# A change to a kernel

A Trainium2 kernel in raw Bass. Each change is traced through the code before it is run; then its result is given, and at the end why.

## The kernel

This version passes the check below.

~~~python
import concourse.bass as bass
from concourse import mybir
from contextlib import ExitStack
def flamingo_gated_block(nc, x_d, ctx_d, gx_d, gf_d, wg_d, wu_d, wd_d, didx_d, out_d):
    nc.disable_value_cache = True
    f32, f16, bf16, i32 = mybir.dt.float32, mybir.dt.float16, mybir.dt.bfloat16, mybir.dt.int32
    ALU = mybir.AluOpType
    ACT = mybir.ActivationFunctionType
    AX = mybir.AxisListType
    B, S, D = x_d.shape
    SK = ctx_d.shape[1]
    I = wg_d.shape[0]
    P = 128
    H = 16
    HD = D // H
    SCALE = HD ** -0.5
    MASKED = -10000.0
    QT = S // P
    NG, GH = 4, 4
    NEAR = SK - S
    NF = 9
    FL = NEAR // NF
    NT = NF + QT
    KT = [(FL * t, FL) for t in range(NF)] + [(NEAR + P * i, P) for i in range(QT)]
    ST = 3 * HD + 1
    IT = I // P
    DC = D // P
    GC = 4
    CW = I // GC
    FP8_MAX = 448.0
    EXP_BITS = 0x7F800000
    MIN_EXP, ROUND = 2.0 ** -6, 1.5 * 2.0 ** 20
    NEG = -1.0e30
    EPS = 1e-5
    VW = 2 * HD + 1
    LAG = 3
    MAX_AT = 14
    UNITS = GH * NT
    CH = 52
    on_dve = [n % 4 == 1 for n in range(NG * UNITS)]
    low_at = [sum(on_dve[m] == on_dve[n] for m in range(n + 1)) for n in range(NG * UNITS)]
    DVE_LOW = sum(on_dve)
    POOL_LOW = NG * UNITS - DVE_LOW
    assert NF * FL == NEAR and IT * P == I
    chunks = []
    for hh in range(GH):
        for qt in range(QT):
            end = NEAR + P * (qt + 1)
            for c in range((end + 511) // 512):
                chunks.append((hh, qt, c, 512 * c, min(512 * c + 512, end)))
    assert len(chunks) == CH
    with ExitStack() as ctx:
        def sb(name, shape, dt=f32):
            return ctx.enter_context(nc.sbuf_tensor(name, shape, dt))
        def sem(name):
            return ctx.enter_context(nc.semaphore(name))
        idf = sb("idf", [P, P])
        idh = sb("idh", [P, P], f16)
        idb = sb("idb", [P, P], bf16)
        onesf = sb("onesf", [P, P])
        later = sb("later", [P, P])
        maskT = sb("maskT", [P, P], bf16)
        floor = sb("floor", [P, GH, QT])
        count = sb("count", [P, QT])
        cneg = sb("cneg", [P, 1])
        half = sb("half", [P, QT])
        gates = sb("gates", [1, 2])
        tg = sb("tg", [P, 2])
        idx = sb("idx", [P, IT], i32)
        wgu = sb("wgu", [P, DC, 2 * I], bf16)
        wdn = sb("wdn", [P, IT, D], bf16)
        wsb = sb("wsb", [P, 2 * I])
        wdb = sb("wdb", [P, D])
        xs = sb("xs", [P, QT, D])
        ctxt = sb("ctxt", [P, NT, D])
        vst = sb("vst", [P, NT, H, VW], f16)
        kTh = sb("kTh", [P, NG, SK], f16)
        kTl = sb("kTl", [P, NG, SK], f16)
        qTh = sb("qTh", [P, NG, S], f16)
        qTl = sb("qTl", [P, NG, S], f16)
        kst = [sb(f"kst{i}", [ST, GH, SK], f16) for i in range(2)]
        qst = [sb(f"qst{i}", [ST, GH, S], f16) for i in range(2)]
        suf = sb("suf", [P, QT, D])
        NP, NL = 6, 4
        pr = sb("pr", [P, NP, S])
        prh = pr[:, :, :].bitcast(bf16).rearrange("p n (s two) -> p n s two", two=2)[:, :, :, 1]
        prl = sb("prl", [P, NL, S], f16)
        oT = sb("oT", [VW, S])
        stat = sb("stat", [P, QT, 6])
        mv = sb("mv", [P, QT, 2])
        ve = sb("ve", [P, QT])
        rstd = sb("rstd", [P, QT])
        mch = sb("mch", [P, GH, QT, 4])
        mg = sb("mg", [P, GH, QT])
        m16 = sb("m16", [P, 2, GH, QT], f16)
        mrow = sb("mrow", [GH, 2, S], f16)
        w = sb("w", [P, 2, GH, QT])
        cmb = sb("cmb", [P, 2, QT, HD])
        den = sb("den", [P, 3, QT])
        qtT = prl[:, 0:3, :].bitcast(bf16).rearrange("p a b -> p (a b)")[:, 0:IT * P].rearrange("p (c n) -> p c n", c=IT)
        qxT = sb("qxT", [P, DC, P], bf16)
        sc = sb("sc", [P, 8])
        flat = ctxt[:, :, :].rearrange("p t d -> p (t d)")
        t_g, t_u, t_v, t_m = (flat[:, i * I:(i + 1) * I] for i in range(4))
        t_q = flat[:, 4 * I:4 * I + I // 2].bitcast(bf16)
        wring = [flat[:, i * D:(i + 1) * D] for i in range(2)]
        wdt = t_u[:, 0:I]
        diag = flat[:, 4 * I + I // 2:4 * I + I // 2 + P]
        ps = ctx.enter_context(nc.psum_tensor("ps", [P, 8, 512], f32))
        def bank16(n, dt):
            return ps[:, n, :].bitcast(dt)
        consts, gin, idx_in = sem("consts"), sem("gin"), sem("idx_in")
        gate_mm, gate_th = sem("gate_mm"), sem("gate_th")
        wrow_in = [sem("wrow_in0"), sem("wrow_in1")]
        wdn_in, wq_ready, wT_mm, wT_sb, wrow_used = (sem(n) for n in ("wdn_in", "wq_ready", "wT_mm", "wT_sb", "wrow_used"))
        dve_s = sem("dve_s")
        x_in, ctx_in = sem("x_in"), sem("ctx_in")
        var_ready, rstd_ready = sem("var_ready"), sem("rstd_ready")
        xl_ready, tp_mm, hi_done, lo_done = sem("xl_ready"), sem("tp_mm"), sem("hi_done"), sem("lo_done")
        vh_done, low_pool, low_dve = sem("vh_done"), sem("low_pool"), sem("low_dve")
        vst_done, suf_mm, suf_done = sem("vst_done"), sem("suf_mm"), sem("suf_done")
        stk = [sem("stk0"), sem("stk1")]
        mx_mm, mx_red, m_ready, mT_mm, mrow_ready = (sem(n) for n in ("mx_mm", "mx_red", "m_ready", "mT_mm", "mrow_ready"))
        mrow_in = [sem("mrow_in0"), sem("mrow_in1")]
        w_done, qk_mm, ex_done, pv_done = sem("w_done"), sem("qk_mm"), sem("ex_done"), sem("pv_done")
        o_ev, o_tr, o_done = sem("o_ev"), sem("o_tr"), sem("o_done")
        qx_ready, qxT_mm, qxT_sb = sem("qx_ready"), sem("qxT_mm"), sem("qxT_sb")
        gu_mm, g_sc, th_done, gu_used = sem("gu_mm"), sem("g_sc"), sem("th_done"), sem("gu_used")
        qt_ready, qtT_mm, qtT_sb, dn_mm = sem("qt_ready"), sem("qtT_mm"), sem("qtT_sb"), sem("dn_mm")
        y_done, out_st = sem("y_done"), sem("out_st")
        NTP = QT + NT
        STK = 6 * GH * 16
        XT = QT * 16
        NJ = 2 * IT + DC
        block = ctx.enter_context(nc.Block())
        def put_shift(sp, b, g):
            sp.wait_ge(mrow_ready, b * NG + g + 1)
            for hh in range(GH):
                sp.dma_start(qst[g % 2][ST - 1:ST, hh, :], mrow[hh:hh + 1, g % 2, :]).then_inc(mrow_in[g % 2], 16)
        def put_stacks(sp, b, g):
            if g >= 2:
                sp.wait_ge(pv_done, b * NG * UNITS + (g - 1) * UNITS)
            for part, (kp, qp) in enumerate(((kTh, qTh), (kTl, qTh), (kTh, qTl))):
                to = slice(HD * part, HD * part + HD)
                for r in range(GH):
                    rows = slice(HD * r, HD * r + HD)
                    sp.dma_start(kst[g % 2][to, r, :], kp[rows, g, :]).then_inc(stk[g % 2], 16)
                    sp.dma_start(qst[g % 2][to, r, :], qp[rows, g, :]).then_inc(stk[g % 2], 16)
        @block.sync
        def _(sp):
            sp.dma_start(idx[:, :], didx_d.rearrange("(p t) -> p t", t=IT)).then_inc(idx_in, 16)
            sp.dma_start(gates[0:1, 0:1], gx_d.rearrange("(a n) -> a n", a=1)).then_inc(gin, 16)
            sp.dma_start(gates[0:1, 1:2], gf_d.rearrange("(a n) -> a n", a=1)).then_inc(gin, 16)
            for o in range(DC):
                sp.wait_ge(wrow_used, 2 * IT + o)
                sp.dma_start(wdt, wd_d[o * P:(o + 1) * P, :]).then_inc(wdn_in, 16)
            sp.wait_ge(wT_sb, NJ)
            with sp.Fori(0, B) as b:
                sp.dma_start(xs[:, :, :], x_d[b].rearrange("(t p) d -> p t d", p=P)).then_inc(x_in, 16)
                sp.dma_start(ctxt[0:FL, 0:NF, :], ctx_d[b, 0:NEAR, :].rearrange("(t p) d -> p t d", p=FL)).then_inc(ctx_in, 16)
                sp.dma_start(ctxt[:, NF:NT, :], ctx_d[b, NEAR:SK, :].rearrange("(t p) d -> p t d", p=P)).then_inc(ctx_in, 16)
                sp.wait_ge(hi_done, b * NTP + NTP)
                sp.wait_ge(lo_done, b * NTP + NTP)
                put_stacks(sp, b, 0)
                put_stacks(sp, b, 1)
                put_shift(sp, b, 0)
                put_shift(sp, b, 1)
                for g in range(2, NG):
                    put_stacks(sp, b, g)
                    put_shift(sp, b, g)
                for qt in range(QT):
                    sp.wait_ge(y_done, b * QT + qt + 1)
                    sp.dma_start(out_d[b, qt * P:(qt + 1) * P, :], xs[:, qt, :]).then_inc(out_st, 16)
                sp.wait_ge(out_st, b * XT + XT)
                sp.nop(nofuse=True)
        @block.gpsimd
        def _(pool):
            nc.gpsimd.memset(idf[:, :], 0.0).then_inc(consts, 1)
            pool.wait_ge(consts, 1)
            nc.gpsimd.memset(onesf[:, :], 1.0).then_inc(consts, 1)
            pool.wait_ge(consts, 2)
            nc.gpsimd.memset(maskT[:, :], 0.0).then_inc(consts, 1)
            pool.wait_ge(consts, 3)
            nc.gpsimd.memset(floor[:, :, :], MASKED / SCALE).then_inc(consts, 1)
            pool.wait_ge(consts, 4)
            nc.gpsimd.memset(cneg[:, :], MASKED).then_inc(consts, 1)
            pool.wait_ge(consts, 5)
            nc.gpsimd.memset(half[:, :], -0.5).then_inc(consts, 1)
            pool.wait_ge(consts, 6)
            nc.gpsimd.memset(vst[:, :, :, 2 * HD:VW], 1.0).then_inc(consts, 1)
            pool.wait_ge(consts, 7)
            nc.gpsimd.memset(kst[0][ST - 1:ST, :, :], 1.0).then_inc(consts, 1)
            pool.wait_ge(consts, 8)
            nc.gpsimd.memset(kst[1][ST - 1:ST, :, :], 1.0).then_inc(consts, 1)
            pool.wait_ge(consts, 9)
            nc.gpsimd.memset(mch[:, :, :, :], -3.0e38).then_inc(consts, 1)
            pool.wait_ge(consts, 10)
            nc.gpsimd.iota(count[:, :], [[-P, QT]], base=S - 1, channel_multiplier=-1,
                           allow_small_or_imprecise_dtypes=True).then_inc(consts, 1)
            pool.wait_ge(consts, 11)
            nc.gpsimd.affine_select(out=idf[:, :], in_=idf[:, :], compare_op=ALU.not_equal, fill=1.0, base=0,
                                    pattern=[[-1, P]], channel_multiplier=1).then_inc(consts, 1)
            pool.wait_ge(consts, 12)
            nc.gpsimd.affine_select(out=maskT[:, :], in_=maskT[:, :], compare_op=ALU.is_ge, fill=NEG, base=0,
                                    pattern=[[1, P]], channel_multiplier=-1).then_inc(consts, 1)
            pool.wait_ge(consts, 13)
            nc.gpsimd.affine_select(out=later[:, :], in_=onesf[:, :], compare_op=ALU.is_gt, fill=0.0, base=0,
                                    pattern=[[-1, P]], channel_multiplier=1).then_inc(consts, 1)
            pool.wait_ge(consts, 14)
            nc.gpsimd.affine_select(out=floor[:, :, :], in_=floor[:, :, :], compare_op=ALU.is_gt, fill=-3.0e38,
                                    base=S - 1, pattern=[[0, GH], [-P, QT]], channel_multiplier=-1).then_inc(consts, 1)
            pool.wait_ge(consts, 15)
            nc.gpsimd.tensor_copy(idh[:, :], idf[:, :]).then_inc(consts, 1)
            pool.wait_ge(consts, 16)
            nc.gpsimd.tensor_copy(idb[:, :], idf[:, :]).then_inc(consts, 1)
            pool.wait_ge(consts, 17)
            pool.wait_ge(idx_in, 16)
            for j in range(2 * IT):
                if j >= 2:
                    pool.wait_ge(wrow_used, j - 1)
                nc.gpsimd.indirect_dma_start(
                    out=wring[j % 2], out_offset=None, in_=(wg_d if j % 2 == 0 else wu_d)[:, :],
                    in_offset=bass.IndirectOffsetOnAxis(ap=idx[:, j // 2:j // 2 + 1], axis=0)).then_inc(wrow_in[j % 2], 16)
            with pool.Fori(0, B) as b:
                pool.wait_ge(var_ready, 2 * b + 1)
                nc.gpsimd.tensor_tensor(rstd[:, :], ve[:, :], half[:, :], ALU.pow).then_inc(rstd_ready, 1)
                for t, (k0, kn) in enumerate(KT):
                    pool.wait_ge(vh_done, b * NT + t + 1)
                    nc.gpsimd.tensor_tensor(vst[0:kn, t, :, HD:2 * HD],
                                            ctxt[0:kn, t, :].rearrange("p (h d) -> p h d", h=H),
                                            vst[0:kn, t, :, 0:HD], ALU.subtract).then_inc(vst_done, 1)
                for n in range(NG * UNITS):
                    if on_dve[n]:
                        continue
                    t = n % NT
                    q0 = max(0, t - NF) * P
                    kn = KT[t][1]
                    if n >= NL:
                        pool.wait_ge(pv_done, b * NG * UNITS + n - NL + 1)
                    pool.wait_ge(ex_done, b * NG * UNITS + n + 1)
                    nc.gpsimd.tensor_tensor(prl[0:kn, n % NL, q0:S], pr[0:kn, n % NP, q0:S], prh[0:kn, n % NP, q0:S],
                                            ALU.subtract).then_inc(low_pool, 1)
                pool.wait_ge(var_ready, 2 * b + 2)
                nc.gpsimd.tensor_tensor(rstd[:, :], ve[:, :], half[:, :], ALU.pow).then_inc(rstd_ready, 1)
        def act_shift(act, b, g):
            act.wait_ge(m_ready, b * NG + g + 1)
            nc.scalar.activation(w[:, g % 2, :, :], m16[:, g % 2, :, :], ACT.Exp, bias=cneg[:, 0:1],
                                 scale=SCALE).then_inc(w_done, 1)
            act.wait_ge(mT_mm, b * NG + g + 1)
            if g >= 2:
                act.wait_ge(mrow_in[g % 2], b * 2 * GH * 16 + (g // 2) * GH * 16)
            nc.scalar.copy(mrow[:, g % 2, :], bank16(7, f16)[0:GH, 0:S]).then_inc(mrow_ready, 1)
        def act_out(act, b, h):
            act.wait_ge(pv_done, b * NG * UNITS + (h + 1) * NT)
            if h >= 1:
                act.wait_ge(o_tr, b * H + h)
            nc.scalar.copy(oT[:, :], ps[0:VW, 2 + h % 2, :]).then_inc(o_ev, 1)
        @block.scalar
        def _(act):
            act.wait_ge(consts, 17)
            act.wait_ge(gate_mm, 1)
            nc.scalar.activation(tg[:, :], ps[:, 3, 0:2], ACT.Tanh).then_inc(gate_th, 1)
            for j in range(NJ):
                act.wait_ge(wT_mm, j + 1)
                if j < 2 * IT:
                    t, c0 = j // 2, (j % 2) * I
                    nc.scalar.copy(wgu[:, :, c0 + t * P:c0 + (t + 1) * P],
                                   bank16(6, bf16)[:, 0:D].rearrange("p (c n) -> p c n", c=DC))
                    nc.scalar.copy(wsb[:, c0 + t * P:c0 + (t + 1) * P], ps[:, 4, 0:P]).then_inc(wT_sb, 1)
                else:
                    o = j - 2 * IT
                    nc.scalar.copy(wdn[:, 0:8, o * P:(o + 1) * P],
                                   bank16(6, bf16).rearrange("p (c n) -> p c n", c=8))
                    nc.scalar.copy(wdn[:, 8:IT, o * P:(o + 1) * P],
                                   bank16(7, bf16)[:, 0:(IT - 8) * P].rearrange("p (c n) -> p c n", n=P))
                    nc.scalar.copy(wdb[:, o * P:(o + 1) * P], ps[:, 4, 0:P]).then_inc(wT_sb, 1)
            with act.Fori(0, B) as b:
                for i in range(NTP):
                    act.wait_ge(tp_mm, b * NTP + i + 1)
                    src = ps[:, 6 + i % 2, :].rearrange("p (g n) -> p g n", g=NG)
                    if i < QT:
                        nc.scalar.copy(qTh[:, :, i * P:(i + 1) * P], src).then_inc(hi_done, 1)
                    else:
                        k0, kn = KT[i - QT]
                        nc.scalar.copy(kTh[:, :, k0:k0 + kn], src[:, :, 0:kn]).then_inc(hi_done, 1)
                for t, (k0, kn) in enumerate(KT):
                    nc.scalar.copy(vst[0:kn, t, :, 0:HD],
                                   ctxt[0:kn, t, :].rearrange("p (h d) -> p h d", h=H)).then_inc(vh_done, 1)
                for qt in range(QT):
                    act.wait_ge(suf_mm, b * QT + qt + 1)
                    nc.scalar.copy(suf[:, qt, :], ps[:, 2 + qt % 2, :]).then_inc(suf_done, 1)
                act_shift(act, b, 0)
                for g in range(NG):
                    for u in range(UNITS):
                        hh, t = divmod(u, NT)
                        q0 = max(0, t - NF) * P
                        kn = KT[t][1]
                        n = g * UNITS + u
                        act.wait_ge(qk_mm, b * NG * UNITS + n + 1)
                        if n >= NP:
                            act.wait_ge(pv_done, b * NG * UNITS + n - NP + 1)
                        nc.scalar.activation(pr[0:kn, n % NP, q0:S], ps[0:kn, n % 2, q0:S], ACT.Exp,
                                             scale=SCALE).then_inc(ex_done, 1)
                        if u == MAX_AT + CH // 2 + 2 and g + 1 < NG:
                            act_shift(act, b, g + 1)
                        if t == LAG and n >= NT:
                            act_out(act, b, g * GH + hh - 1)
                act_out(act, b, H - 1)
                for qt in range(QT):
                    act.wait_ge(qxT_mm, b * QT + qt + 1)
                    nc.scalar.copy(qxT[:, :, :], bank16(6, bf16)[:, 0:D].rearrange("p (c n) -> p c n", c=DC)).then_inc(qxT_sb, 1)
                    for c in range(GC):
                        n = qt * GC + c
                        act.wait_ge(g_sc, b * QT * GC + n + 1)
                        nc.scalar.activation(t_v[:, c * CW:(c + 1) * CW], t_g[:, c * CW:(c + 1) * CW], ACT.Tanh,
                                             scale=0.5).then_inc(th_done, 1)
                    act.wait_ge(qtT_mm, b * QT + qt + 1)
                    nc.scalar.copy(qtT[:, 0:8, :], bank16(6, bf16).rearrange("p (c n) -> p c n", c=8))
                    nc.scalar.copy(qtT[:, 8:IT, :],
                                   bank16(7, bf16)[:, 0:(IT - 8) * P].rearrange("p (c n) -> p c n", n=P)).then_inc(qtT_sb, 1)
        def max_chunk(pe, b, g, j):
            hh, qt, c, k0, k1 = chunks[j]
            n = g * CH + j
            if j == 0:
                pe.wait_ge(stk[g % 2], b * 2 * STK + (g // 2 + 1) * STK)
            if n >= 2:
                pe.wait_ge(mx_red, b * NG * CH + n - 1)
            bank = 4 + n % 2
            d0 = NEAR + P * qt
            lo, hi = max(k0, d0), min(k1, d0 + P)
            last = nc.tensor.matmul(ps[:, bank, 0:k1 - k0], qst[g % 2][0:ST - 1, hh, qt * P:(qt + 1) * P],
                                    kst[g % 2][0:ST - 1, hh, k0:k1], start=True, stop=(hi <= lo))
            if hi > lo:
                last = nc.tensor.matmul(ps[:, bank, lo - k0:hi - k0], maskT[:, :], idb[:, lo - d0:hi - d0],
                                        start=False, stop=True)
            last.then_inc(mx_mm, 1)
        def shift_rows(pe, b, g):
            pe.wait_ge(m_ready, b * NG + g + 1)
            for qt in range(QT):
                last = nc.tensor.transpose(bank16(7, f16)[0:GH, qt * P:(qt + 1) * P], m16[:, g % 2, :, qt], idh[:, :])
            last.then_inc(mT_mm, 1)
        def score_unit(pe, b, g, u):
            hh, t = divmod(u, NT)
            k0, kn = KT[t]
            n = g * UNITS + u
            q0 = max(0, t - NF) * P
            if n >= 2:
                pe.wait_ge(ex_done, b * NG * UNITS + n - 1)
            last = nc.tensor.matmul(ps[0:kn, n % 2, q0:S], kst[g % 2][:, hh, k0:k0 + kn], qst[g % 2][:, hh, q0:S],
                                    start=True, stop=(t < NF))
            if t >= NF:
                last = nc.tensor.matmul(ps[:, n % 2, q0:q0 + P], idb[:, :], maskT[:, :], start=False, stop=True)
            last.then_inc(qk_mm, 1)
        def value_unit(pe, b, g, u):
            hh, t = divmod(u, NT)
            kn = KT[t][1]
            n = g * UNITS + u
            h = g * GH + hh
            q0 = max(0, t - NF) * P
            if t == 0 and h >= 2:
                pe.wait_ge(o_ev, b * H + h - 1)
            if on_dve[n]:
                pe.wait_ge(low_dve, b * DVE_LOW + low_at[n])
            else:
                pe.wait_ge(low_pool, b * POOL_LOW + low_at[n])
            for part, exps in enumerate((prh[0:kn, n % NP, q0:S], prl[0:kn, n % NL, q0:S])):
                last = nc.tensor.matmul(ps[0:VW, 2 + h % 2, q0:S], vst[0:kn, t, h, :], exps,
                                        start=(t == 0 and part == 0), stop=(t == NT - 1 and part == 1))
            last.then_inc(pv_done, 1)
        def turn_out(pe, b, h):
            pe.wait_ge(o_ev, b * H + h + 1)
            if h >= 1:
                pe.wait_ge(o_done, b * H + h)
            pe.nop(nofuse=True)
            for qt in range(QT):
                last = nc.tensor.transpose(ps[:, 6, qt * VW:(qt + 1) * VW],
                                           oT[:, qt * P:(qt + 1) * P], idf[0:VW, 0:VW])
            last.then_inc(o_tr, 1)
        def ffn_tile(pe, b, qt):
            pe.wait_ge(qx_ready, b * QT + qt + 1)
            for c in range(DC):
                last = nc.tensor.transpose(bank16(6, bf16)[:, c * P:(c + 1) * P], t_q[:, c * P:(c + 1) * P], idb[:, :])
            last.then_inc(qxT_mm, 1)
            pe.wait_ge(qxT_sb, b * QT + qt + 1)
            for c in range(GC):
                n = qt * GC + c
                if n >= 2:
                    pe.wait_ge(gu_used, b * QT * GC + n - 1)
                for side in range(2):
                    for k in range(DC):
                        last = nc.tensor.matmul(ps[:, 2 * (n % 2) + side, 0:CW], qxT[:, k, :],
                                                wgu[:, k, side * I + c * CW:side * I + (c + 1) * CW],
                                                start=(k == 0), stop=(k == DC - 1))
                last.then_inc(gu_mm, 1)
            pe.wait_ge(qt_ready, b * QT + qt + 1)
            for c in range(IT):
                last = nc.tensor.transpose(bank16(6 + c // 8, bf16)[:, (c % 8) * P:(c % 8 + 1) * P],
                                           t_q[:, c * P:(c + 1) * P], idb[:, :])
            last.then_inc(qtT_mm, 1)
            pe.wait_ge(qtT_sb, b * QT + qt + 1)
            if qt >= 1:
                pe.wait_ge(y_done, b * QT + qt)
            for c in range(IT):
                last = nc.tensor.matmul(ps[:, 4, :], qtT[:, c, :], wdn[:, c, :], start=(c == 0), stop=(c == IT - 1))
            last.then_inc(dn_mm, 1)
        @block.tensor
        def _(pe):
            pe.wait_ge(consts, 17)
            pe.wait_ge(gin, 32)
            nc.tensor.matmul(ps[:, 3, 0:2], onesf[0:1, :], gates[0:1, :], start=True, stop=True).then_inc(gate_mm, 1)
            for j in range(NJ):
                pe.wait_ge(wq_ready, j + 1)
                if j >= 1:
                    pe.wait_ge(wT_sb, j)
                quant = (t_q[:, 0:D].rearrange("p (c n) -> p c n", c=DC) if j < 2 * IT
                         else t_q.rearrange("p (n c) -> p c n", c=IT))
                for c in range(DC if j < 2 * IT else IT):
                    nc.tensor.transpose(bank16(6 + c // 8, bf16)[:, (c % 8) * P:(c % 8 + 1) * P],
                                        quant[:, c, :], idb[:, :])
                nc.tensor.matmul(ps[:, 4, 0:P], onesf[:, :], diag, start=True, stop=True).then_inc(wT_mm, 1)
            with pe.Fori(0, B) as b:
                for i in range(NTP):
                    if i < QT:
                        pe.wait_ge(xl_ready, b * QT + i + 1)
                        src, kn = pr[:, i % 2, :], P
                    else:
                        if i == QT:
                            pe.wait_ge(ctx_in, b * 32 + 32)
                        kn = KT[i - QT][1]
                        src = ctxt[0:kn, i - QT, :]
                    if i >= 2:
                        pe.wait_ge(lo_done, b * NTP + i - 1)
                    for g in range(NG):
                        last = nc.tensor.transpose(ps[:, 6 + i % 2, g * P:g * P + kn], src[:, g * P:(g + 1) * P],
                                                   idf[0:kn, 0:kn])
                    last.then_inc(tp_mm, 1)
                for qt in range(QT):
                    if qt >= 2:
                        pe.wait_ge(suf_done, b * QT + qt - 1)
                    for i in range(qt, QT):
                        last = nc.tensor.matmul(ps[:, 2 + qt % 2, :], (later if i == qt else onesf)[:, :],
                                                ctxt[:, NF + i, :], start=(i == qt), stop=(i == QT - 1))
                    last.then_inc(suf_mm, 1)
                pe.wait_ge(suf_done, b * QT + QT)
                pe.wait_ge(vst_done, b * NT + NT)
                for j in range(CH):
                    max_chunk(pe, b, 0, j)
                shift_rows(pe, b, 0)
                for g in range(NG):
                    pe.wait_ge(mrow_in[g % 2], b * 2 * GH * 16 + (g // 2 + 1) * GH * 16)
                    for u in range(UNITS + LAG):
                        if u < UNITS:
                            score_unit(pe, b, g, u)
                            if g + 1 < NG and 0 <= u - MAX_AT < CH // 2:
                                max_chunk(pe, b, g + 1, 2 * (u - MAX_AT))
                                max_chunk(pe, b, g + 1, 2 * (u - MAX_AT) + 1)
                            if g + 1 < NG and u == MAX_AT + CH // 2 + 2:
                                shift_rows(pe, b, g + 1)
                        if u >= LAG:
                            value_unit(pe, b, g, u - LAG)
                        if u < UNITS and u % NT == LAG + 3 and g * GH + u // NT >= 1:
                            turn_out(pe, b, g * GH + u // NT - 1)
                turn_out(pe, b, H - 1)
                for qt in range(QT):
                    ffn_tile(pe, b, qt)
        class Steps:
            def __init__(self, dve, base):
                self.dve, self.base, self.n = dve, base, 0
            def step(self, ins):
                ins.then_inc(dve_s, 1)
                self.n += 1
                return ins
            def settle(self):
                self.dve.wait_ge(dve_s, self.base + self.n)
        def round_fp8(s, out, v, m):
            s.settle()
            s.step(nc.vector.tensor_scalar(m.bitcast(i32), v.bitcast(i32), EXP_BITS, None, ALU.bitwise_and))
            s.settle()
            s.step(nc.vector.tensor_scalar(m, m, MIN_EXP, ROUND, ALU.max, ALU.mult))
            s.settle()
            s.step(nc.vector.tensor_tensor(v, v, m, ALU.add))
            s.settle()
            return nc.vector.tensor_tensor(out, v, m, ALU.subtract)
        BATCH_STEPS = 2 * 2 * QT + 2 * NG + 8 * H + 20 * QT
        def norm_stats(dve, s, b, which):
            for qt in range(QT):
                s.step(nc.vector.bn_stats(stat[:, qt, :], xs[:, qt, :]))
            s.settle()
            dve.nop(nofuse=True)
            for qt in range(QT):
                s.step(nc.vector.bn_aggr(mv[:, qt, :], stat[:, qt, :]))
            s.settle()
            nc.vector.tensor_scalar(ve[:, :], mv[:, :, 1], EPS, None, ALU.add).then_inc(var_ready, 1)
            dve.wait_ge(rstd_ready, 2 * b + which + 1)
        def max_reduce(dve, s, b, g, j):
            hh, qt, c, k0, k1 = chunks[j]
            n = g * CH + j
            dve.wait_ge(mx_mm, b * NG * CH + n + 1)
            nc.vector.tensor_reduce(mch[:, hh, qt, c:c + 1], ps[:, 4 + n % 2, 0:k1 - k0], AX.X, ALU.max).then_inc(mx_red, 1)
        def low_part(dve, b, n):
            t = n % NT
            q0, kn = max(0, t - NF) * P, KT[t][1]
            if n >= NL:
                dve.wait_ge(pv_done, b * NG * UNITS + n - NL + 1)
            dve.wait_ge(ex_done, b * NG * UNITS + n + 1)
            nc.vector.tensor_tensor(prl[0:kn, n % NL, q0:S], pr[0:kn, n % NP, q0:S], prh[0:kn, n % NP, q0:S],
                                    ALU.subtract).then_inc(low_dve, 1)
        def max_finish(dve, s, b, g):
            dve.wait_ge(mx_red, b * NG * CH + (g + 1) * CH)
            if g >= 1:
                dve.wait_ge(m_ready, b * NG + g)
            s.step(nc.vector.tensor_reduce(mg[:, :, :], mch[:, :, :, :], AX.X, ALU.max))
            s.settle()
            s.step(nc.vector.tensor_tensor(mg[:, :, :], mg[:, :, :], floor[:, :, :], ALU.max))
            s.settle()
            nc.vector.tensor_scalar(m16[:, g % 2, :, :], mg[:, :, :], -1.0, None, ALU.mult).then_inc(m_ready, 1)
        def join_out(dve, s, b, h):
            g, hh = divmod(h, GH)
            cols = slice(h * HD, (h + 1) * HD)
            ww = w[:, g % 2, hh, :]
            got = ps[:, 6, 0:QT * VW].rearrange("p (t d) -> p t d", t=QT)
            wide = [P, QT, HD]
            dve.wait_ge(w_done, b * NG + g + 1)
            s.settle()
            s.step(nc.vector.tensor_tensor(den[:, 0, :], ww, count[:, :], ALU.mult))
            s.step(nc.vector.tensor_tensor(cmb[:, 0, :, :], suf[:, :, cols], ww.unsqueeze(2).broadcast_to(wide), ALU.mult))
            dve.wait_ge(o_tr, b * H + h + 1)
            s.settle()
            s.step(nc.vector.tensor_tensor(den[:, 1, :], den[:, 0, :], got[:, :, 2 * HD], ALU.add))
            s.step(nc.vector.tensor_tensor(cmb[:, 1, :, :], cmb[:, 0, :, :], got[:, :, 0:HD], ALU.add))
            s.settle()
            nc.vector.tensor_tensor(cmb[:, 1, :, :], cmb[:, 1, :, :], got[:, :, HD:2 * HD], ALU.add).then_inc(o_done, 1)
            s.settle()
            s.step(nc.vector.reciprocal(den[:, 2, :], den[:, 1, :]))
            s.settle()
            s.step(nc.vector.tensor_scalar(den[:, 0, :], den[:, 2, :], tg[:, 0:1], None, ALU.mult))
            s.settle()
            dve.wait_ge(o_done, b * H + h + 1)
            s.step(nc.vector.tensor_tensor(cmb[:, 0, :, :], cmb[:, 1, :, :],
                                           den[:, 0, :].unsqueeze(2).broadcast_to(wide), ALU.mult))
            s.settle()
            s.step(nc.vector.tensor_tensor(xs[:, :, cols], xs[:, :, cols], cmb[:, 0, :, :], ALU.add))
        def ffn_rows(dve, s, b, qt):
            xc, v = pr[:, 0, :], pr[:, 1, :]
            if qt >= 1:
                dve.wait_ge(y_done, b * QT + qt)
            s.step(nc.vector.tensor_scalar(xc, xs[:, qt, :], mv[:, qt, 0:1], rstd[:, qt:qt + 1], ALU.subtract, ALU.mult))
            s.settle()
            s.step(nc.vector.tensor_reduce(sc[:, 0:1], xc, AX.X, ALU.max, apply_absolute_value=True))
            s.settle()
            s.step(nc.vector.tensor_scalar(sc[:, 1:2], sc[:, 0:1], 1.0 / FP8_MAX, None, ALU.mult))
            s.settle()
            s.step(nc.vector.reciprocal(sc[:, 2:3], sc[:, 1:2]))
            s.step(nc.vector.tensor_scalar(sc[:, 3:4], sc[:, 1:2], 0.5, None, ALU.mult))
            s.settle()
            s.step(nc.vector.tensor_scalar(v, xc, sc[:, 2:3], None, ALU.mult))
            round_fp8(s, t_q[:, 0:D], v, t_m[:, 0:D]).then_inc(qx_ready, 1)
            for c in range(GC):
                n = qt * GC + c
                cols = slice(c * CW, (c + 1) * CW)
                dve.wait_ge(gu_mm, b * QT * GC + n + 1)
                nc.vector.scalar_tensor_tensor(t_g[:, cols], ps[:, 2 * (n % 2), 0:CW], sc[:, 1:2], wsb[:, cols],
                                               ALU.mult, ALU.mult).then_inc(g_sc, 1)
                nc.vector.scalar_tensor_tensor(t_u[:, cols], ps[:, 2 * (n % 2) + 1, 0:CW], sc[:, 3:4],
                                               wsb[:, I + c * CW:I + (c + 1) * CW], ALU.mult, ALU.mult).then_inc(gu_used, 1)
            dve.wait_ge(th_done, b * QT * GC + (qt + 1) * GC)
            dve.wait_ge(g_sc, b * QT * GC + (qt + 1) * GC)
            s.step(nc.vector.scalar_tensor_tensor(t_v, t_v, 1.0, t_g, ALU.add, ALU.mult))
            dve.wait_ge(gu_used, b * QT * GC + (qt + 1) * GC)
            s.settle()
            s.step(nc.vector.tensor_tensor(t_v, t_v, t_u, ALU.mult))
            s.settle()
            s.step(nc.vector.tensor_reduce(sc[:, 4:5], t_v, AX.X, ALU.max, apply_absolute_value=True))
            s.settle()
            s.step(nc.vector.tensor_scalar(sc[:, 5:6], sc[:, 4:5], 1.0 / FP8_MAX, None, ALU.mult))
            s.settle()
            s.step(nc.vector.reciprocal(sc[:, 6:7], sc[:, 5:6]))
            s.step(nc.vector.tensor_scalar(sc[:, 7:8], sc[:, 5:6], tg[:, 1:2], None, ALU.mult))
            s.settle()
            s.step(nc.vector.tensor_scalar(t_v, t_v, sc[:, 6:7], None, ALU.mult))
            round_fp8(s, t_q, t_v, t_m).then_inc(qt_ready, 1)
            dve.wait_ge(dn_mm, b * QT + qt + 1)
            s.step(nc.vector.scalar_tensor_tensor(t_m[:, 0:D], ps[:, 4, :], sc[:, 7:8], wdb[:, :], ALU.mult, ALU.mult))
            s.settle()
            nc.vector.tensor_tensor(xs[:, qt, :], xs[:, qt, :], t_m[:, 0:D], ALU.add).then_inc(y_done, 1)
        @block.vector
        def _(dve):
            dve.wait_ge(consts, 17)
            s = Steps(dve, 0)
            for j in range(NJ):
                if j < 2 * IT:
                    dve.wait_ge(wrow_in[j % 2], 16 * (j // 2 + 1))
                    rows, n = wring[j % 2], D
                else:
                    dve.wait_ge(wdn_in, 16 * (j - 2 * IT + 1))
                    rows, n = wdt, I
                if j >= 1:
                    dve.wait_ge(wT_mm, j)
                v, m = t_v[:, 0:n], t_m[:, 0:n]
                s.step(nc.vector.tensor_reduce(sc[:, 0:1], rows, AX.X, ALU.max, apply_absolute_value=True))
                s.settle()
                s.step(nc.vector.tensor_scalar(sc[:, 1:2], sc[:, 0:1], 1.0 / FP8_MAX, None, ALU.mult))
                s.settle()
                s.step(nc.vector.reciprocal(sc[:, 2:3], sc[:, 1:2]))
                s.settle()
                s.step(nc.vector.tensor_scalar(diag, idf[:, :], sc[:, 1:2], None, ALU.mult))
                nc.vector.tensor_scalar(v, rows, sc[:, 2:3], None, ALU.mult).then_inc(wrow_used, 1)
                dve.wait_ge(wrow_used, j + 1)
                round_fp8(s, t_q[:, 0:n], v, m).then_inc(wq_ready, 1)
            setup = s.n
            with dve.Fori(0, B) as b:
                s = Steps(dve, b * BATCH_STEPS + setup)
                dve.wait_ge(x_in, b * 16 + 16)
                norm_stats(dve, s, b, 0)
                for qt in range(QT):
                    if qt >= 2:
                        dve.wait_ge(tp_mm, b * NTP + qt - 1)
                    nc.vector.tensor_scalar(pr[:, qt % 2, :], xs[:, qt, :], mv[:, qt, 0:1], rstd[:, qt:qt + 1],
                                            ALU.subtract, ALU.mult).then_inc(xl_ready, 1)
                for i in range(NTP):
                    dve.wait_ge(hi_done, b * NTP + i + 1)
                    src = ps[:, 6 + i % 2, :].rearrange("p (g n) -> p g n", g=NG)
                    if i < QT:
                        hi, lo, kn = qTh[:, :, i * P:(i + 1) * P], qTl[:, :, i * P:(i + 1) * P], P
                    else:
                        k0, kn = KT[i - QT]
                        hi, lo = kTh[:, :, k0:k0 + kn], kTl[:, :, k0:k0 + kn]
                    nc.vector.tensor_tensor(lo, src[:, :, 0:kn], hi, ALU.subtract).then_inc(lo_done, 1)
                for j in range(CH):
                    max_reduce(dve, s, b, 0, j)
                max_finish(dve, s, b, 0)
                dve.wait_ge(suf_done, b * QT + QT)
                dve.wait_ge(gate_th, 1)
                for g in range(NG):
                    for u in range(UNITS):
                        if g + 1 < NG and 0 <= u - MAX_AT < CH // 2:
                            max_reduce(dve, s, b, g + 1, 2 * (u - MAX_AT))
                            max_reduce(dve, s, b, g + 1, 2 * (u - MAX_AT) + 1)
                        if g + 1 < NG and u == MAX_AT + CH // 2:
                            max_finish(dve, s, b, g + 1)
                        if u >= 1 and on_dve[g * UNITS + u - 1]:
                            low_part(dve, b, g * UNITS + u - 1)
                        if u % NT == LAG + 4 and g * GH + u // NT >= 1:
                            join_out(dve, s, b, g * GH + u // NT - 1)
                join_out(dve, s, b, H - 1)
                s.settle()
                norm_stats(dve, s, b, 1)
                for qt in range(QT):
                    ffn_rows(dve, s, b, qt)
                assert s.n == BATCH_STEPS, s.n
_INS = ['x', 'ctx_2048', 'g_xattn', 'g_ffn', 'L0_ffn_w_gate', 'L0_ffn_w_up', 'L0_ffn_w_down', 'L0_ffn_down_reorder_index']
def kernel(**inputs):
    import numpy as np
    import concourse.bacc as bacc
    from concourse import mybir as mb
    from concourse.bass_utils import run_bass_kernel_spmd as run
    nc = bacc.Bacc("TRN2", target_bir_lowering=False, num_devices=1)
    arrays, args = {}, []
    for name in _INS:
        a = np.ascontiguousarray(inputs[name])
        arrays[f"in_{name}"] = a
        args.append(nc.dram_tensor(f"in_{name}", a.shape, mb.dt.from_np(a.dtype), kind="ExternalInput").ap())
    out = nc.dram_tensor("out_0", inputs['x'].shape, mb.dt.float32, kind="ExternalOutput").ap()
    flamingo_gated_block(nc, *args, out)
    r = run(nc, [arrays], core_ids=[0])
    return r.results[0]["out_0"]
~~~

## The check

Each version is built for the chip and then run in the instruction-level simulator with its race detector on. The run must end, and the outputs must be finite and agree with the reference within bounds. A version can fail by a data race, a semaphore race, a deadlock, NaN or inf, wrong values, a read of memory that it has not written, or a refusal by the build. The simulator fills memory that was never written with NaN and refuses most reads of bytes that still belong to an earlier tile.

## Change 1, to the kernel above

~~~diff
--- before.py
+++ after.py
@@ -37,7 +37,8 @@
     MAX_AT = 14
     UNITS = GH * NT
     CH = 52
-    on_dve = [n % 4 == 1 for n in range(NG * UNITS)]
+    on_dve = [n % 2 == 1 and (n // UNITS == NG - 1 or not MAX_AT <= n % UNITS < MAX_AT + CH // 2)
+              for n in range(NG * UNITS)]
     low_at = [sum(on_dve[m] == on_dve[n] for m in range(n + 1)) for n in range(NG * UNITS)]
     DVE_LOW = sum(on_dve)
     POOL_LOW = NG * UNITS - DVE_LOW
@@ -632,7 +633,7 @@
                 dve.wait_ge(suf_done, b * QT + QT)
                 dve.wait_ge(gate_th, 1)
                 for g in range(NG):
-                    for u in range(UNITS):
+                    for u in range(UNITS + 1):
                         if g + 1 < NG and 0 <= u - MAX_AT < CH // 2:
                             max_reduce(dve, s, b, g + 1, 2 * (u - MAX_AT))
                             max_reduce(dve, s, b, g + 1, 2 * (u - MAX_AT) + 1)
@@ -640,7 +641,7 @@
                             max_finish(dve, s, b, g + 1)
                         if u >= 1 and on_dve[g * UNITS + u - 1]:
                             low_part(dve, b, g * UNITS + u - 1)
-                        if u % NT == LAG + 4 and g * GH + u // NT >= 1:
+                        if u < UNITS and u % NT == LAG + 4 and g * GH + u // NT >= 1:
                             join_out(dve, s, b, g * GH + u // NT - 1)
                 join_out(dve, s, b, H - 1)
                 s.settle()
~~~

### Trace

1. Hunks in order.
 - Hunk 1 alters `on_dve`, and through it `low_at`, `DVE_LOW`, `POOL_LOW`. It touches which engine writes each `prl[.., n % NL, ..]`, and `low_dve`/`low_pool`.
 - Hunk 2 gives the vector group loop a 53rd trip.
 - Hunk 3 adds `u < UNITS` to the `join_out` condition.

2. Sizes. `CH` = 52 = 4 × 13 and S = 512 give QT = 4, NT = 13, UNITS = 52, NG·UNITS = 208. UNITS is even, so the parity of n is that of u. For g = 0..2 the vector units are odd u in 1..13 (7) and 41..51 (6), 13 per group. For g = 3 there are 26. DVE_LOW = 65, POOL_LOW = 143, sum 208. Every name in the comprehension is defined above it, and `not` covers the whole chained comparison.

3. Is every vector unit issued exactly once? `low_part` runs at trip u for u-1. Unit 51 is now on the vector engine, so it needs u = 52, which the new range supplies. At u = 52, u - MAX_AT = 38 is outside 0..25 and u is not 40, so no `max_reduce` or `max_finish` repeats. 52 % 13 = 0, so no join either way. Joins stay at u = 7, 20, 33, 46. `low_part` never calls `s.step`, so `BATCH_STEPS` holds.

4. Do the counts match? For n = 0,1,2,3,4,5 `low_at` is 1,1,2,2,3,3. Middle: n = 13 is the 7th vector unit, n = 15 goes to Pool, n = 41 is the 8th. n = 207 gives 65, n = 206 gives 143. Pool skips exactly the vector units, and PE waits `b * DVE_LOW + low_at[n]` or the Pool form. Each semaphore has one producing engine, working in n order. ScalarE, VectorE and GpSimdE are strict FIFO by the Trainium skill's PSUM page, so neighbouring vector increments keep their order.

5. Do Pool and vector collide in a `prl` slot? Before, slot 1 was vector only. Now slots 1 and 3 change owner: n = 13 (vector) then n = 17 (Pool) in slot 1; n = 37 (Pool) then n = 41 (vector). Both writers wait `pv_done >= n - NL + 1`; for n = 17 that is 14, unit 13 finished. PE read unit 13 only after `low_dve` reached 7. So the old write and the old read both precede the new write. The same chain covers 37 to 41, and 51 (vector) to 55, slot 3 (u = 3, vector).

6. Units n < 4 have no `pv_done` wait. In a later batch n = 3 is now a vector write to slot 3; the previous tenant is n = 207, also vector. Its PE read precedes the new score matmul in PE's program order, and `ex_done` follows `qk_mm`. Matmuls complete in order by the Trainium skill's TensorE page. The `qtT` view uses slots 0..2, and its PE reads are behind the same chain.

7. `pr` reuse: ACT writes slot n % 6 after `pv_done >= n - 5`, unit n - 6. PE passed that unit only after its low part completed, whichever engine did it. Closed for both readers.

8. Deadlock near joins? The vector trip u = 7 waits `o_tr` from PE position 6, which needs value unit 3 of that group, supplied at vector trip 4. Trip 8's `low_part(7)` is needed by PE position 10 only. At u = 46, `low_part(45)` wants score 45 and unit 41 (PE position 44); the join wants PE position 45, whose value unit is 42, on Pool. No cycle.

9. Deadlock near the maxima? Trip 14 reduces chunks 0 and 1 from PE position 14, then does unit 13, needing unit 9 (position 12). PE position 16 needs chunk 2 reduced at trip 15 and value 13. `put_stacks(g+1)` needs only group g-1 finished. `max_finish` at trip 40 has no vector low part nearby for g < 3; PE position 42 takes `m_ready`, ACT's shift follows exp 42, and `low_part(41)` needs unit 37 (PE position 40). Closed.

10. Last trip: `low_part(51)` at 52 needs exp 51 and unit 47, PE position 50. PE uses it at position 54. For g = 3 it precedes `join_out(15)`, whose `turn_out` needs it first. That order is the right one.

11. Operands: the vector `tensor_tensor` keeps its SBUF-only operands starting at partition 0, with rows `0:kn` and columns `q0:S` equal to Pool's. Values are the same subtraction, and no PSUM bank is newly touched.

12. Forecast: no fault found. The riskiest new access is the alternating Pool/vector write of slots 1 and 3, closed by `pv_done >= n - NL + 1` together with PE's wait on the right low semaphore.

Verdict before the run: it passes the check (chance of passing: 95 in 100).

### Result

The version passed the check.

## Why change 1 passed

A near version deadlocked:

~~~text
DeadlockException: Deadlock detected!
simulate(): machine quiescent with 11 timeline(s) still parked — deadlock:
  Core 0: ACT waits for PE, PE waits for DVE, DVE waits for ACT.
  The program has branches, so an instruction said to be still to come may never run.
  Core 0: ACT is stuck at I-18030 (FusedRegOps, just before kernel.py:303): qk_mm (Sem137) is 52 and must be >= 53. PE I-7277 (Matmult, kernel.py:350) adds 1 on each pass of its loop, and PE is stuck in that loop at I-8559; 207 more instructions would add to it.
[cut]
~~~

From that version to this one:

~~~diff
--- before.py
+++ after.py
@@ -634,5 +634,5 @@
                 dve.wait_ge(gate_th, 1)
                 for g in range(NG):
-                    for u in range(UNITS):
+                    for u in range(UNITS + 1):
                         if g + 1 < NG and 0 <= u - MAX_AT < CH // 2:
                             max_reduce(dve, s, b, g + 1, 2 * (u - MAX_AT))
@@ -642,5 +642,5 @@
                         if u >= 1 and on_dve[g * UNITS + u - 1]:
                             low_part(dve, b, g * UNITS + u - 1)
-                        if u % NT == LAG + 4 and g * GH + u // NT >= 1:
+                        if u < UNITS and u % NT == LAG + 4 and g * GH + u // NT >= 1:
                             join_out(dve, s, b, g * GH + u // NT - 1)
                 join_out(dve, s, b, H - 1)
~~~

`low_part` for unit u runs one trip later, at u + 1, and under the new `on_dve` unit 51 of every group belongs to VectorE. In the kernel before the change it did not: 51, 103, 155 and 207 all leave 3 under `n % 4`, so Pool wrote them. `for u in range(UNITS + 1)` gives trip 52, which issues `low_part` for unit 51.

The near version stops at trip 51, so that increment is missing. In group 0 `low_dve` can reach only 12, while `value_unit` for n = 51 waits for 13. The message reports `qk_mm` at 52 where ACT needs 53: all group 0 scores are done and n = 52 never starts, since PE is likely held in the tail at that value unit (the message does not name its wait). DVE has moved on to n = 53: its `pv_done` wait of 50 is met, but `ex_done` needs 54, which fits "DVE waits for ACT". The deciding rule comes from the code: every unit PE waits for needs exactly one increment.

Slots stay safe through `pv_done >= n - NL + 1` in both writers. The guard `u < UNITS` is inert, since 52 % 13 = 0, not 7.

On a chip. No chip run of this version is shown, and a pass in the simulator leaves that open.

The trace in hindsight. The forecast was right. Step 3 decided it: unit 51 "needs u = 52, which the new range supplies"; step 10 adds that this trip waits for nothing behind itself. The recounted figures hold: 13 vector units in each of groups 0 to 2 and 26 in group 3, 65 and 143 in all, unit 37 at PE position 40 and unit 47 at position 50. S = 512 in step 2 is inferred, as the input shapes are not printed, though the chunk count and the bank size fit it. Step 12 calls the slot 1 and 3 hand-over the riskiest access, while the near run shows the extra trip to be the line that matters most. The pass settles the doubts of steps 5 to 9 for the simulator only.

To carry over. When work issued one trip late is reassigned between engines, check that the last unit of each group still has a trip that issues it, and that each engine's increments match the counts the consumer waits for.
